# A change to a kernel

A Trainium2 kernel in raw Bass. Each change is traced through the code before it is run; then its result is given, and at the end why.

## The inputs

The reference program's inputs, by name, type and shape:

~~~text
x: float32 [32, 128, 128]
ctx_1024: float32 [32, 77, 128]
L0_xattn_Wq: float32 [128, 128]
L0_xattn_bq: float32 [128]
L0_xattn_Wk: float32 [128, 128]
L0_xattn_bk: float32 [128]
L0_xattn_Wv: float32 [128, 128]
L0_xattn_bv: float32 [128]
L0_xattn_Wo: float32 [128, 128]
L0_xattn_bo: float32 [128]
L0_ffn_Wg: float32 [8, 128]
L0_ffn_W1: float32 [8, 256, 128]
L0_ffn_b1: float32 [8, 256]
L0_ffn_W2: float32 [8, 256, 128]
L0_ffn_b2: float32 [8, 256]
L0_ffn_W3: float32 [8, 128, 256]
L0_ffn_b3: float32 [8, 128]
L1_xattn_Wq: float32 [128, 128]
L1_xattn_bq: float32 [128]
L1_xattn_Wk: float32 [128, 128]
L1_xattn_bk: float32 [128]
L1_xattn_Wv: float32 [128, 128]
L1_xattn_bv: float32 [128]
L1_xattn_Wp: float32 [128, 128]
L1_xattn_bp: float32 [128]
L1_ffn_rW: float32 [128, 8]
L1_ffn_rb: float32 [8]
L1_ffn_W1: float32 [8, 128, 512]
L1_ffn_b1: float32 [8, 512]
L1_ffn_W2: float32 [8, 512, 128]
L1_ffn_b2: float32 [8, 128]
L1_ffn_sW1: float32 [2, 128, 512]
L1_ffn_sb1: float32 [2, 512]
L1_ffn_sW2: float32 [2, 512, 128]
L1_ffn_sb2: float32 [2, 128]
~~~

## The kernel

This version passes the check below. Parts that the changes do not touch are left out, as marked.

~~~python
import numpy as np
import concourse.bass as bass
from concourse import mybir
from contextlib import ExitStack
F32 = mybir.dt.float32
F32R = mybir.dt.float32r
BF16 = mybir.dt.bfloat16
F16 = mybir.dt.float16
I32 = mybir.dt.int32
ALU = mybir.AluOpType
ACT = mybir.ActivationFunctionType
AX = mybir.AxisListType
P = 128
NT = 32
NK = 77
H = 16
DH = P // H
HG = 4
NG = H // HG
# ... lines 20 to 22 left out
NPAIR = NT * TOPK
# ... lines 24 to 42 left out
NTOK = NT * P
# ... lines 44 to 47 left out
NGRP = NT // GT
CT = GT
NCH = NT // CT
NPS = CT * TOPK
HALF = H // 2
SPAN = HALF * NK
NCK = -(-SPAN // P)
# ... lines 55 to 68 left out
K_REV = K_H4 + HG
# ... lines 70 to 80 left out
def constants():
# ... lines 82 to 90 left out
    c[:, K_H4:K_REV] = i[:, None] // DH % HG == np.arange(HG)
# ... lines 92 to 128 left out
def value_pieces():
    out = []
    for h in range(HALF):
        for c in range(NCK):
            f0, f1 = max(h * NK, c * P), min((h + 1) * NK, (c + 1) * P)
            if f0 < f1:
                b = 3 * (h // HG) + c - 2 * (h // HG)
                out.append((h, f0 - h * NK, f1 - h * NK, f0 - c * P, b * 32 + h % HG * DH))
# ... lines 137 to 143 left out
def spread_constants():
    c = np.zeros((P, D_N), np.float32)
    k, f = np.arange(P), np.arange(P)
    for t in range(GT):
        for b in range(6):
            for r in range(P):
                h = (P * chunk_of(b) + r) // NK
                if h // HG == b // 3:
                    at = (t * 6 + b) * 32 + t * HG + h % HG
                    c[r, [at, at + 16]] = 1.0
        src = 32 * (f // 32) + HG * t + f % 32 // DH
        c[:, D_X + t * P:D_X + (t + 1) * P] = k[:, None] == src[None, :]
    return c
def after(eng, sem, count):
    if isinstance(count, int) and count <= 0:
        return
    eng.wait_ge(sem, count)
# ... lines 161 to 177 left out
W_R1 = W_P1 + P
W_N = W_R1 + E
def build(nc, a, out):
    ctx = ExitStack()
    with ctx:
        sems = {}
        def S(name):
            if name not in sems:
                sems[name] = ctx.enter_context(nc.semaphore(name))
            return sems[name]
        def sb(name, shape, dt=F32):
            return ctx.enter_context(nc.sbuf_tensor(name, shape, dt))
        x_sb = sb("x_sb", [P, NT, P])
        xa = sb("xa", [P, NT, TOPK, ROW])
        ids = sb("ids", [P, NPAIR], I32)
        w_all = sb("w_all", [P, NWB * WMAX])
        w_blk = [w_all[:, i * WMAX:(i + 1) * WMAX] for i in range(NWB)]
        w_sh = sb("w_sh", [P, WSC])
        sb2 = sb("sb2", [P, 1])
        cst = sb("cst", [P, K_N])
        wa = sb("wa", [P, W_N])
        wq0, wk0, wv0, wo0 = (wa[:, i:i + P] for i in (W_Q0, W_K0, W_V0, W_O0))
        wq1, wk1, wv1, wp1 = (wa[:, i:i + P] for i in (W_Q1, W_K1, W_V1, W_P1))
        wr = [wa[:, i:i + E] for i in (W_R0, W_R1)]
        qk_col = wa[:, 0:4]
        bias = sb("bias", [P, 6, P])
        rb = sb("rb", [P, E])
        tri = sb("tri", [P, P], BF16)
        pairm = sb("pairm", [P, P], BF16)
        same = sb("same", [P, P], BF16)
        ones_b = sb("ones_b", [P, 1], BF16)
        ones_row = sb("ones_row", [1, P])
        ones_3 = sb("ones_3", [3, NK], BF16)
        parts = sb("parts", [3, 3, P], BF16)
        rest = sb("rest", [3, P])
        bias_3 = sb("bias_3", [3, P], BF16)
        ident = cst[:, K_ID:K_TRI]
        warm = sb("warm", [P, P])
# ... lines 216 to 222 stand in the diff
        cxm = sb("cxm", [P, 3, GT * H])
        lent = [sb(f"lent{i}", [P, 1024])[:] for i in range(2)]
        lg = sb("lg", [P, NT, E])
        lg2 = sb("lg2", [P, CT, E])
        eqs = sb("eqs", [P, CT, E])
        top = sb("top", [P, TOPK, CT])
        first = sb("first", [P, TOPK, CT])
        high_ = [sb(f"high{i}", [P, CT], I32) for i in range(2)]
        oh = sb("oh", [P, NT, TOPK, E], BF16)
        delta = [sb(f"delta{i}", [P, CT]) for i in range(2)]
        exd = [sb(f"exd{i}", [P, CT]) for i in range(2)]
        wsum = sb("wsum", [P, CT])
        gate = [xa[:, :, c, P + 1:P + 2].rearrange("p t o -> p (t o)") for c in range(TOPK)]
        csum = sb("csum", [P, NCH, P], BF16)
        down_m = sb("down_m", [P, P], BF16)
        vals = sb("vals", [P, 3], BF16)
        left = sb("left", [P, NGRP])
        big = sb("big", [P, 1])
        odd = sb("odd", [P, 1])
        needs = sb("needs", [P, NGRP + 1], BF16)
        class_ = sb("class_", [P, NGRP], BF16)
        order_ = sb("order_", [P, 2 * NGRP])
        place = sb("place", [P, 1])
        halved = sb("halved", [P, 1])
        halves_ = sb("halves_", [P, 1], BF16)
        small_ = sb("small_", [P, 1])
        place1 = sb("place1", [P, 1])
        place2 = sb("place2", [P, 1])
        at1 = sb("at1", [P, NB], BF16)
        at2 = sb("at2", [P, NB], BF16)
        read_by = sb("read_by", [P, 1], BF16)
        late = sb("late", [P, 1], BF16)
        row_at = sb("row_at", [1, NB])
        upto = sb("upto", [1, NB])
        low = sb("low", [1, NYB])
        low_i = sb("low_i", [1, NYB], I32)
        e_i = sb("e_i", [1, 3, NB], I32)
        tail_i = sb("tail_i", [1, E], I32)
# ... lines 261 to 270 left out
        xeT_all = sb("xeT_all", [P, NT * P])
# ... lines 272 to 274 left out
        ctx_all = xeT_all[:, 0:NT * NK]
        dcst = xeT_all[:, NT * NK:NT * NK + D_N]
        pT = [[w[:] for w in ws] for ws in (wide, hS)]
        kblk = [[b[i][:].rearrange("p c n -> p (c n)")[:, k * HG * NK:(k + 1) * HG * NK]
# ... lines 279 to 293 left out
        quads = [ctx.enter_context(nc.psum_tensor(f"quad{i}", [P, 2048], F32)) for i in range(2)]
        pairs = [q[:, i * 1024:(i + 1) * 1024] for q in quads for i in range(2)]
        bank = [p[:, i * 512:(i + 1) * 512] for p in pairs for i in range(2)]
        nums_ = [p[:].rearrange("p (t c) -> p t c", t=GT) for p in pairs]
# ... lines 298 to 305 left out
        def value_stage(u):
            at = V_STAGE + u % 2 * GT * P
            return w_all[0:NK, at:at + GT * P]
        def kvm(g):
            return kvm_all[:, g * GT * KVC:(g + 1) * GT * KVC].rearrange("p (t c) -> p t c", t=GT)
        def unit_columns(n):
            return (3, NCK - 3)[n % 2] * P
# ... lines 313 to 343 left out
        def _(sp):
# ... lines 345 to 348 left out
            def contexts(t0, t1, name):
                sp.dma_start(ctx_all[:, t0 * NK:t1 * NK].rearrange("d (t k) -> d t k", k=NK),
# ... lines 351 to 365 left out
            contexts(NEARLY * GT, NT, f"ctx_in{NEARLY}")
            inputs(NEARLY * GT, NT, f"x_in{NEARLY}")
# ... lines 368 to 379 left out
            def routed(l):
# ... lines 381 to 388 left out
                def block_rows(u, r=None):
# ... lines 390 to 393 left out
                    if u == u0 + NFRONT:
                        sp.wait_ge(S(f"rows{l}"), TOPK * 16 * (NT - GT))
# ... lines 396 to 425 left out
                    if u + AHEAD < u1:
                        block_rows(u + AHEAD)
                    for g in range(G_READ):
                        if u - u0 == slots_for(g) + 1:
                            for k in range(NYB):
                                sp.wait_ge(S(f"y_out{k}"), landed(u0 + slots_for(g), k))
                            results(l, g)
                    for g in range(G_STORED if l else 0):
                        if u - u0 == slots_for(g) + 6:
                            sp.wait_ge(S("combined"), NGRP + g + 1)
                            stored_group(sp, g)
                    i = u - u1 + NYB
                    if l and i >= 0:
                        if i == 0:
                            sp.wait_ge(S("low_set"), 1)
                        counts.append(sp.value_load(low_i[0:1, i:i + 1], min_val=16, max_val=2 * 16 * 2 * NQ))
                if l:
                    for k in range(NYB):
                        sp.wait_ge(S(f"y_out{k}"), counts[k])
                    results(l, G_READ)
                for k in range(NYB):
                    sp.wait_ge(S(f"y_out{k}"), landed(u1, k))
                for g in range(G_READ + l, NGRP):
                    results(l, g)
            def results(l, g):
                for c, name in ((0, "low_in"), (1, "high_in")):
                    r = c * NTOK + g * GT * P
                    sp.dma_start(xa[:, GT * g:GT * (g + 1), c, 0:P],
                                 y_dram[l][r:r + GT * P, :].rearrange("(t p) d -> p t d", p=P))\
                        .then_inc(S(f"{name}{g}"), 16)
            routed(0)
            routed(1)
            sp.wait_ge(S("stored"), 16 * NGRP)
        @block.gpsimd
        def _(pool):
            g = nc.gpsimd
            g.memset(half4[:], -0.5).then_inc(S("pool_const"), 1)
            g.memset(ebase[:], float(np.exp(1.0))).then_inc(S("pool_const"), 1)
# ... lines 464 to 470 stand in the diff
            links = [0]
            def link(ins):
                links[0] += 1
                ins.then_inc(S("pool_link"), 1)
                pool.wait_ge(S("pool_link"), links[0])
            def inverse_std(l, w, name, u):
                pool.wait_ge(S(f"{name}_var"), NGRP * l + u + 1)
                if name == "ln" and l == 0:
                    after(pool, S("xn_ready0"), u)
                link(g.tensor_scalar(ve4[w][:], mv4[w][:, :, 1], EPS, None, ALU.add))
                link(g.tensor_tensor(rstd4[w][:], ve4[w][:], half4[:], ALU.pow))
                link(g.tensor_tensor(nmr4[w][:], mv4[w][:, :, 0], rstd4[w][:], ALU.mult))
                g.tensor_scalar(nmr4[w][:], nmr4[w][:], -1.0, None, ALU.mult).then_inc(S(f"{name}_norm"), 1)
            def gate_exp(l, c):
                k = NCH * l + c
                pool.wait_ge(S("delta"), k + 1)
                if k == 0:
                    pool.wait_ge(S("ids_in"), 16)
                hi, ts = high_[c % 2], slice(c * CT, (c + 1) * CT)
                to = ids[:].rearrange("p (t c) -> p t c", c=TOPK)
                for i, op in ((0, ALU.add), (1, ALU.subtract)):
                    g.tensor_tensor(xa[:, ts, i, P].bitcast(I32), to[:, ts, i], hi[:], op).then_inc(S("ids_set"), 1)
                g.tensor_tensor(exd[c % 2][:], ebase[:], delta[c % 2][:], ALU.pow).then_inc(S("gexp"), 1)
            def scatter(l, c, a_, b):
                pool.wait_ge(S("slots"), NCH * l + c + 1)
                pool.wait_ge(S("ids_set"), TOPK * (NCH * l + c + 1))
                if l == 1:
                    pool.wait_ge(S("xe_ready1"), 2 * (c + 1))
                for j in range(a_, b):
                    i = NPS * c + j
                    g.indirect_dma_start(xs_dram[l], bass.IndirectOffsetOnAxis(ap=slot_i[:, i:i + 1], axis=0),
                                         xa[:, GT * c + j // TOPK, j % TOPK, :], None)\
                        .then_inc(S("rows_last" if c == U_LAST else f"rows{l}"), 16)
            def attention0():
                def residual_bias(u):
                    pool.wait_ge(S("xn_ready0"), u + 1)
                    pool.wait_ge(S("bias0_ready"), 1)
                    xg = x_sb[:, GT * u:GT * (u + 1), :]
                    g.tensor_tensor(xg, xg, bias[:, 0, :].unsqueeze(1).to_broadcast([P, GT, P]), ALU.add)\
                        .then_inc(S("x_bias0"), 1)
                def keys(u):
                    pool.wait_ge(S("kf_ready"), u + 1)
                    after(pool, S("s_done"), GT * (u - 1))
                    for t in range(GT):
                        last = g.tensor_tensor(kblk[u % 2][t].rearrange("p (h k) -> p h k", h=HG),
                                               kf4[:, t * NK:(t + 1) * NK].unsqueeze(1).to_broadcast([P, HG, NK]),
                                               cst[:, K_H4:K_REV].unsqueeze(2).to_broadcast([P, HG, NK]), ALU.mult)
                    last.then_inc(S("kblk_ready"), 1)
                for v in range(-1, NGRP):
# ... lines 520 to 531 left out
                    if v == -1:
                        g.tensor_copy(kvm_all[:].rearrange("p (t c) -> p t c", t=NT)[:, :, P + H:KVC],
                                      cst[:, K_H16:K_H4].unsqueeze(1).to_broadcast([P, NT, H])).then_inc(S("kvm_const"), 1)
# ... lines 535 to 577 left out
            def rows_sorted(l):
                pool.wait_ge(S("xs_padded"), 16 * (l + 1) * E)
                pool.wait_ge(S(f"rows{l}"), TOPK * 16 * (NT - GT))
# ... lines 581 to 589 left out
        def _(act):
# ... lines 591 to 598 left out
            act.wait_ge(S("pool_const"), 7)
# ... lines 600 to 605 left out
            def keep_input(u):
                act.wait_ge(S("lne_norm"), u + 1)
                for t in range(GT):
                    last = normed(1, t, xa[:, GT * u + t, :, 0:P],
                                  x_sb[:, GT * u + t, :].unsqueeze(1).to_broadcast([P, TOPK, P]))
# ... lines 611 to 618 left out
            def context_values(g):
                act.wait_ge(S("cx_vals"), g + 1)
                copy_out(kvm(g)[0:NK, :, 0:P], bank[2 + g % 2][0:NK, :].rearrange("k (t d) -> k t d", t=GT))\
                    .then_inc(S("cx_v"), 1)
            def context_exp(g):
                act.wait_ge(S("cx_sub"), g + 1)
                s_.activation(cxk[g][0:NK, :], cxk[g][0:NK, :], ACT.Exp).then_inc(S("cx_exp"), 1)
            def attention0():
                def exps(T, gs):
                    for gr in gs:
                        G = NG * T + gr
                        act.wait_ge(S("t_done"), G + 1)
                        after(act, S("pvn_done"), T - 1)
                        n = unit_columns(gr)
                        s_.activation(pT[T % 2][gr][:, 0:n], bank[4 + gr % 2][:, 0:n], ACT.Exp, scale=SCALE)\
# ... lines 634 to 646 left out
                def key_features(u):
                    act.wait_ge(S("k_done"), u + 1)
                    after(act, S("kblk_ready"), u)
                    s_.activation(kf4[:], bank[7][:, 0:GT * NK], ACT.Identity, bias=qk_col[:, 1:2])\
                        .then_inc(S("kf_ready"), 1)
                def values_kept(u):
# ... lines 653 to 656 left out
                    copy_out(value_stage(u), bank[7 if u else 5][0:NK, :]).then_inc(S("v_kept"), 1)
# ... lines 658 to 669 left out
                for T in range(-GT, NT):
# ... lines 671 to 820 left out
        def _(dve):
            v = nc.vector
            links = [0]
            def link(ins):
                links[0] += 1
                ins.then_inc(S("route"), 1)
                dve.wait_ge(S("route"), links[0])
            def choose(l, c, k):
                ts = slice(c * CT, (c + 1) * CT)
                def over_e(ap):
                    return ap.unsqueeze(2).to_broadcast([P, CT, E])
                rev = cst[:, K_REV:K_BASE].unsqueeze(1).to_broadcast([P, CT, E])
# ... lines 833 to 838 left out
                link(v.reduce_max(top[:, k, :], src, AX.X))
                link(v.tensor_tensor(eqs[:], src, over_e(top[:, k, :]), ALU.is_equal))
                link(v.tensor_tensor(eqs[:], eqs[:], rev, ALU.mult))
                link(v.reduce_max(first[:, k, :], eqs[:], AX.X))
                link(v.tensor_tensor(oh[:, ts, k, :], rev, over_e(first[:, k, :]), ALU.is_equal))
                if k == 1:
                    after(dve, S("gexp"), NCH * l + c - 1)
                    link(v.tensor_tensor(delta[c % 2][:], top[:, 1, :], top[:, 0, :], ALU.subtract))
                    link(v.tensor_tensor(top[:, 0, :], first[:, 0, :], first[:, 1, :], ALU.is_lt))
                    v.tensor_scalar(high_[c % 2][:], top[:, 0, :], float(NTOK), None, ALU.mult).then_inc(S("delta"), 1)
            def sums(l, c):
                n = NPS * E
                dve.wait_ge(S("colsum"), NCH * l + c + 1)
                v.tensor_copy(csum[0:n, c, :], rank_bank(l)[0:n, 0:1].to_broadcast([n, P])).then_inc(S("csum"), 1)
# ... lines 853 to 861 left out
            def slots(l, c):
# ... lines 863 to 866 left out
                link(v.tensor_tensor(posn[:, 0:n, :], rank_bank(l)[:, 0:n * E].rearrange("p (c e) -> p c e", e=E),
                                     cst[:, K_BASE:K_DOWN].unsqueeze(1).to_broadcast([P, n, E]), ALU.add))
                link(v.tensor_tensor(posn[:, 0:n, :], posn[:, 0:n, :], oh[:, ts, :, :].rearrange("p t c e -> p (t c) e"),
                                     ALU.mult))
                link(v.reduce_sum(slot[:, 0:n], posn[:, 0:n, :], AX.X))
# ... lines 872 to 876 left out
            def list_classes(l):
                dve.wait_ge(S("counts"), l + 1)
                link(v.tensor_tensor(left[:], list_bank(l)[:, E:E + NGRP], cst[:, K_LEV:K_LEV + 1].to_broadcast([P, NGRP]),
                                     ALU.subtract))
                link(v.tensor_single_scalar(big[:], left[:, NGRP - 1:NGRP], float(P), ALU.is_gt))
                link(v.scalar_tensor_tensor(needs[:, 1:NGRP + 1], left[:], 0.0, big[:].to_broadcast([P, NGRP]),
                                            ALU.is_gt, ALU.mult))
                v.scalar_tensor_tensor(odd[:], left[:, NGRP - 1:NGRP], 0.0, big[:], ALU.is_gt, ALU.subtract)
                v.tensor_tensor(class_[:], needs[:, 1:NGRP + 1], needs[:, 0:NGRP], ALU.subtract)
                v.tensor_single_scalar(late[:], left[:, NGRP - 2:NGRP - 1], float(BLK), ALU.is_lt)
                v.tensor_single_scalar(read_by[:], left[:, G_READ:G_READ + 1], 0.0, ALU.is_gt).then_inc(S("list_made"), 1)
            def list_halves(l):
# ... lines 889 to 893 left out
                link(v.reduce_sum(place[:], order_[:], AX.X))
# ... lines 895 to 898 left out
                link(v.tensor_tensor(at1[:], cst[:, K_BIGS:K_SMALLS], place[:].to_broadcast([P, NB]), ALU.is_equal))
            def list_slots(l):
# ... lines 901 to 904 left out
                v.tensor_tensor(at2[:], cst[:, K_SMALLS:K_SPARE], place2[:].to_broadcast([P, NB]), ALU.is_equal)
# ... lines 906 to 917 left out
            def low_counts():
                need = list_bank(1)[0:1, 64 + 3 * NB:64 + 4 * NB]
                link(v.tensor_tensor(upto[:], need, cst[0:1, K_AFTER:K_N], ALU.mult))
                link(v.reduce_max(low[:], upto[:].rearrange("p (j k) -> p k j", k=NYB), AX.X))
                v.tensor_scalar(low_i[:], low[:], 16.0, None, ALU.max).then_inc(S("low_set"), 1)
            def routed(l):
# ... lines 924 to 939 left out
                def outputs(u):
# ... lines 941 to 944 left out
                    v.tensor_tensor(y, down_bank(u)[:, 0:n * P].rearrange("p (t d) -> p t d", t=n),
                                    w_blk[u % NWB][:, ycol:ycol + P].unsqueeze(1).to_broadcast([P, n, P]), ALU.add)\
                        .then_inc(S("y_sum"), 1)
                    if l == 1:
                        dve.wait_ge(S("y_sum"), u + 1)
                        v.tensor_tensor(y, y, xr[u % NXR][:, 0:n, P + 1:P + 2].to_broadcast([P, n, P]), ALU.mult)\
# ... lines 951 to 1005 left out
                xg = x_sb[:, GT * g:GT * (g + 1), :]
                v.tensor_tensor(xg, xg, xa[:, GT * g:GT * (g + 1), c, 0:P], ALU.add).then_inc(S(done), 1)
            def moments(l, w, name, u):
                for t in range(GT):
                    last = v.bn_stats(bns[w][:, t, :], x_sb[:, GT * u + t, :])
                link(last)
                if name == "ln" and l == 0:
                    after(dve, S("ln_norm"), u)
                for t in range(GT):
                    last = v.bn_aggr(mv4[w][:, t, :], bns[w][:, t, :])
                last.then_inc(S(f"{name}_var"), 1)
            def heads(ap):
                return ap.rearrange("p (h d) -> p h d", d=DH)
            def context_shift(g):
                k = heads(bank[g % 2][0:NK, :])
                dve.wait_ge(S("cx_keys"), g + 1)
                after(dve, S("cx_sub"), g)
                link(v.reduce_max(cxm[0:NK, 0, :], k, AX.X))
                v.tensor_tensor(heads(cxk[g][0:NK, :]), k, cxm[0:NK, 0, :].unsqueeze(2).to_broadcast([NK, GT * H, DH]),
                                ALU.subtract).then_inc(S("cx_sub"), 1)
            def context_soft(g, step):
                cx = heads(cxk[g][0:NK, :])
                if step == 0:
                    dve.wait_ge(S("cx_exp"), g + 1)
                    after(dve, S("cx_soft"), g)
                    link(v.reduce_sum(cxm[0:NK, 1, :], cx, AX.X))
                if step == 1:
                    link(v.reciprocal(cxm[0:NK, 2, :], cxm[0:NK, 1, :]))
                if step == 2:
                    v.tensor_tensor(cx, cx, cxm[0:NK, 2, :].unsqueeze(2).to_broadcast([NK, GT * H, DH]), ALU.mult)\
                        .then_inc(S("cx_soft"), 1)
            def context_kept(g):
                got = pairs[3][:].rearrange("p (b c) -> p b c", b=2)[:, :, 0:2 * (P + 1)]\
                    .rearrange("p b (t c) -> p b t c", t=2)
                kv = kvm(g).rearrange("p (b t) c -> p b t c", b=2)
                dve.wait_ge(S("kvp_done"), g + 1)
                v.tensor_tensor(kv[:, :, :, 0:P], got[:, :, :, 0:P],
                                cst[:, K_BD:K_H16].unsqueeze(1).unsqueeze(1).to_broadcast([P, 2, 2, P]), ALU.mult)
                v.tensor_tensor(kv[:, :, :, P:P + H],
# ... lines 1045 to 1060 stand in the diff
                    dve.wait_ge(S("nd_kept"), GT * u + t + 1)
                    before = nd[:, 1, 0:P] if t == 1 else rden[:]
                    link(v.tensor_tensor(rden[:], before, nd[:, 1, t * P:(t + 1) * P], ALU.add))
                def inverse_sums(u):
                    add_sums(u, 3)
                    v.reciprocal(rden[:], rden[:]).then_inc(S("rden"), 1)
                def logits(u):
                    dve.wait_ge(S("logit_done0"), u + 1)
                    v.tensor_copy(lg[:, GT * u:GT * (u + 1), :], bank[logit_bank(u)][:, 0:GT * E].rearrange("p (t e) -> p t e", e=E))\
                        .then_inc(S("lg_ready"), 1)
                    dve.wait_ge(S("lg_ready"), u + 1)
                def output(u):
                    dve.wait_ge(S("rdx_done"), u + 1)
                    v.tensor_tensor(oT0, nd[:, u % 2 * 2, :], bank[rdx_bank(u)][:], ALU.mult).then_inc(S("o_ready0"), 1)
                def residual(u):
                    dve.wait_ge(S("proj_done0"), u + 1)
                    dve.wait_ge(S("x_bias0"), u + 1)
                    v.tensor_tensor(tiles(u), tiles(u), bank[proj_bank(u)][:].rearrange("p (t d) -> p t d", t=GT), ALU.add)\
                        .then_inc(S("x_added0"), 1)
                    dve.wait_ge(S("x_added0"), u + 1)
                def first_window(v_, s):
                    if s == 0 and live(v_ - 3):
                        gates(0, v_ - 3)
                    if s == 2 and live(v_ - 1):
                        output(v_ - 1)
                    if s == 3 and live(v_ - 1):
                        residual(v_ - 1)
                def second_window(v_, s):
                    if s == 0 and live(v_ - 3):
                        slots(0, v_ - 3)
                    if s == 0 and live(v_ - 1):
                        inverse_sums(v_ - 1)
                    if s == 3 and live(v_ - 1):
                        moments(0, 1, "lne", v_ - 1)
                    if s == (3 if v_ < 0 else 1) and live(v_ + 2):
                        dve.wait_ge(S(f"x_in{min(v_ + 2, NEARLY)}"), 16)
                        moments(0, 0, "ln", v_ + 2)
                    if s == 1 and live(v_ - 2):
                        logits(v_ - 2)
                    if s == 2 and live(v_ - 2):
                        choose(0, v_ - 2, 0)
                        choose(0, v_ - 2, 1)
                    if s == 3 and live(v_ - 2):
                        sums(0, v_ - 2)
                    if s > 1 and live(v_):
                        add_sums(v_, s - 1)
                def key_bias():
                    b = bias[0:3, 3, :]
                    v.memset(ones_3[:], 1.0)
                    link(v.tensor_copy(parts[:, 0, :], b))
                    link(v.tensor_tensor(rest[:], b, parts[:, 0, :], ALU.subtract))
                    link(v.tensor_copy(parts[:, 1, :], rest[:]))
                    link(v.tensor_tensor(rest[:], rest[:], parts[:, 1, :], ALU.subtract))
                    link(v.tensor_copy(parts[:, 2, :], rest[:]))
                    for k in range(3):
                        link(v.tensor_tensor(parts[:, k, :], parts[:, k, :], cst[0:3, K_ID + k:K_ID + k + 1].to_broadcast([3, P]),
                                             ALU.mult))
                    link(v.tensor_tensor(bias_3[:], parts[:, 0, :], parts[:, 1, :], ALU.add))
                    v.tensor_tensor(bias_3[:], bias_3[:], parts[:, 2, :], ALU.add).then_inc(S("bias0_ready"), 1)
                link(v.memset(warm[:], 0.0))
                dve.wait_ge(S("x_in0"), 16)
                moments(0, 0, "ln", 0)
                dve.wait_ge(S("cst_in"), 16)
                v.memset(ones_b[:], 1.0).then_inc(S("dve_const"), 1)
                link(v.memset(needs[:, 0:1], 0.0))
                v.tensor_copy(tri[:], cst[:, K_TRI:K_PAIR]).then_inc(S("dve_const"), 1)
                v.tensor_copy(pairm[:], cst[:, K_PAIR:K_SAME]).then_inc(S("dve_const"), 1)
                v.tensor_copy(same[:], cst[:, K_SAME:K_BD]).then_inc(S("dve_const"), 1)
                v.tensor_copy(down_m[:], cst[:, K_DOWN:K_LEV]).then_inc(S("dve_const"), 1)
                v.tensor_copy(vals[:], cst[:, K_VAL:K_BIGS]).then_inc(S("dve_const"), 1)
                dve.wait_ge(S("head_in"), 16)
                v.tensor_copy(rden[:], qk_col[:, 2:3].to_broadcast([P, P])).then_inc(S("bv_wide"), 1)
                dve.wait_ge(S("kvm_const"), 1)
# ... lines 1134 to 1143 stand in the diff
                        dve.wait_ge(S("bias_in0"), 32)
                        v.tensor_tensor(bias[:, 0, :], bank[6][:, 0:P], bias[:, 1, :], ALU.add)\
                            .then_inc(S("bias0_ready"), 1)
                    if T == 2:
                        key_bias()
                inverse_sums(U_LAST)
                gates(0, U_LAST - 2)
                slots(0, U_LAST - 2)
                output(U_LAST)
                v.tensor_copy(rden[:], qk_col[:, 3:4].to_broadcast([P, P])).then_inc(S("bv_wide"), 1)
                residual(U_LAST)
                moments(0, 1, "lne", U_LAST)
                logits(U_LAST - 1)
                choose(0, U_LAST - 1, 0)
                choose(0, U_LAST - 1, 1)
                sums(0, U_LAST - 1)
                context_shift(0)
                gates(0, U_LAST - 1)
                slots(0, U_LAST - 1)
                context_shift(1)
                logits(U_LAST)
                choose(0, U_LAST, 0)
                choose(0, U_LAST, 1)
                sums(0, U_LAST)
                context_shift(2)
                region_tails(0)
                list_classes(0)
                gates(0, U_LAST)
                slots(0, U_LAST)
                list_halves(0)
                context_shift(3)
                list_slots(0)
                list_rows(0)
                context_shift(4)
                dve.wait_ge(S("bv_done"), 2)
                dve.wait_ge(S("bias_in1"), 16 * 3)
                v.tensor_tensor(bias[:, 5, :], bank[5][:, 0:P], bias[:, 5, :], ALU.add).then_inc(S("bias1_ready"), 1)
                for g in range(5, NGRP):
# ... lines 1182 to 1187 left out
            def over_d(ap):
                return ap.unsqueeze(2).to_broadcast([P, GT * H, DH])
# ... lines 1190 to 1203 left out
            def with_bias(u):
                dve.wait_ge(S("xn_ready1"), u + 1)
                v.tensor_tensor(tiles(u), tiles(u), bias[:, 5, :].unsqueeze(1).to_broadcast([P, GT, P]), ALU.add)\
                    .then_inc(S("x_bias1"), 1)
            def query(u):
                dve.wait_ge(S("q1_done"), u + 1)
                link(v.tensor_tensor(qb4.rearrange("p (t d) -> p t d", t=GT),
                                     line_bank("query", u)[:].rearrange("p (t d) -> p t d", t=GT),
                                     bias[:, 2, :].unsqueeze(1).to_broadcast([P, GT, P]), ALU.add))
                link(v.reduce_max(fmax4[:], heads(qb4), AX.X))
                v.tensor_tensor(heads(qb4), heads(qb4), over_d(fmax4[:]), ALU.subtract).then_inc(S("f_sub"), 1)
# ... lines 1215 to 1221 left out
            def logits(u):
                dve.wait_ge(S("logit_done1"), u + 1)
                v.tensor_tensor(lg[:, GT * u:GT * (u + 1), :],
                                line_bank("logits", u)[:, 0:GT * E].rearrange("p (t e) -> p t e", e=E),
                                rb[:].unsqueeze(1).to_broadcast([P, GT, E]), ALU.add).then_inc(S("lg_ready"), 1)
                dve.wait_ge(S("lg_ready"), NGRP + u + 1)
            def output(u, steps=(0, 1)):
                def by_tile(ap):
                    return ap.rearrange("p (t h d) -> p t h d", t=GT, d=DH)
                def over(a, b):
                    return frec4[:, :, a:b].unsqueeze(3).to_broadcast([P, GT, H, DH])
# ... lines 1233 to 1294 left out
        def _(pe):
# ... lines 1296 to 1298 left out
            def turn(out_, in_):
                return nc.tensor.transpose(out_, in_, ident)
# ... lines 1301 to 1333 left out
                for k, (by1, by2) in enumerate(((vals[:, 0:1], vals[:, 0:1]), (vals[:, 1:2], vals[:, 2:3]),
                                                (ones_b[:], ones_b[:]), (read_by[:], read_by[:]),
                                                (late[:], late[:]))):
                    o_ = list_bank(l)[0:1, 64 + k * NB:64 + (k + 1) * NB]
                    mm(o_, by1, at1[:], start=True, stop=False)
                    last = mm(o_, by2, at2[:], start=False, stop=True)
                last.then_inc(S("list_summed"), 1)
            def context_values(g):
                after(pe, S("cx_v"), g - 1)
                for t in range(GT):
                    at = (GT * g + t) * NK
                    last = one(bank[2 + g % 2][0:NK, t * P:(t + 1) * P], ctx_all[:, at:at + NK], wv1)
                last.then_inc(S("cx_vals"), 1)
            def context_keys(g):
                after(pe, S("cx_sub"), g - 1)
                if g == 0:
                    pe.wait_ge(S("bias0_ready"), 2)
                mm(bank[g % 2][0:NK, :], ones_3[:], bias_3[:].unsqueeze(1).to_broadcast([3, GT, P]), start=True, stop=False)
                for t in range(GT):
                    at = (GT * g + t) * NK
                    last = mm(bank[g % 2][0:NK, t * P:(t + 1) * P], ctx_all[:, at:at + NK], wk1,
                              start=False, stop=(t == GT - 1))
                last.then_inc(S("cx_keys"), 1)
            def context_product(g):
                pe.wait_ge(S("cx_soft"), g + 1)
                after(pe, S("kvm_ready"), g)
                for t in range(GT):
                    at = t // 2 * 512 + t % 2 * (P + 1)
                    last = one(pairs[3][:, at:at + P + 1], cxk[g][0:NK, t * P:(t + 1) * P],
                               kvm(g)[0:NK, t, 0:P + 1])
                last.then_inc(S("kvp_done"), 1)
            def attention0():
                def tile(ap, t):
                    return ap[:, t * P:(t + 1) * P]
                def busy(n, reps, b=3):
                    for _ in range(n):
                        one(bank[b][:, 0:reps * P], warm[:], warm[:].unsqueeze(1).to_broadcast([P, reps, P]))
                def score(T):
                    u, t = divmod(T, GT)
# ... lines 1373 to 1379 stand in the diff
                    last.then_inc(S("s_done"), 1)
# ... lines 1381 to 1392 stand in the diff
                    return tile(pT[T % 2][gr // 2 * 2 + c // 3], c % 3)
                def weighted(T):
                    u, t = divmod(T, GT)
                    pe.wait_ge(S("exp_done"), NG * (T + 1))
                    if t == 0:
                        pe.wait_ge(S("vm_ready"), vm_count(u + 1))
                        if u == 0:
                            pe.wait_ge(S("vm_ready_a"), 16 * NVA)
                    for i in range(3):
                        for gr in range(NG):
                            r = slice(32 * gr, 32 * gr + 32)
                            at = (gr * 3 + i) * 32
                            last = mm(weighted_at[r, u % 2, :], vm(u, t)[:, at:at + 32], weights_of(T, gr, i),
                                      start=(i == 0), stop=(i == 2))
                    last.then_inc(S("pvn_done"), 1)
                def summed(T):
                    u, t = divmod(T, GT)
                    if T == 0:
                        pe.wait_ge(S("dcst_in"), 16)
                    pe.wait_ge(S("exp_done"), NG * (T + 1))
                    for i in range(3):
                        for gr in range(NG):
                            r = slice(32 * gr, 32 * gr + 32)
                            at = (t * 6 + gr % 2 * 3 + i) * 32
                            mm(weighted_at[r, 1 - u % 2, :], dcst[:, at:at + 32], weights_of(T, gr, i), start=(i == 0), stop=(i == 2))
                def logits(u):
                    pe.wait_ge(S("xeT_ready0"), u + 1)
                    for t in range(GT):
                        last = one(bank[logit_bank(u)][:, t * E:(t + 1) * E], tile(xeT0, t), wr[0])
                    last.then_inc(S("logit_done0"), 1)
                def expand(u):
                    pe.wait_ge(S("rden"), u + 1)
                    if u != U_LAST:
                        after(pe, S("lg_ready"), u)
                    for t in range(GT):
                        last = one(tile(bank[rdx_bank(u)], t), dcst[:, D_X + t * P:D_X + (t + 1) * P], rden[:])
                    last.then_inc(S("rdx_done"), 1)
                def kept_turned(u):
# ... lines 1431 to 1433 left out
                    for t in range(GT):
                        last = turn(tile(bank[kept_bank(u)], t), xa[:, GT * u + t, 0, 0:P])
                    last.then_inc(S("xeT_done0"), 1)
                def keys(u):
                    after(pe, S("qT_ready"), u)
                    if u == 0:
                        pe.wait_ge(S("head_in"), 16)
                    pe.wait_ge(S(f"ctx_in{min(u, NEARLY)}"), 16)
                    one(bank[7][:, 0:GT * NK], wk0, ctx_all[:, u * GT * NK:(u + 1) * GT * NK])\
                        .then_inc(S("k_done"), 1)
                def values(u):
                    pe.wait_ge(S("kf_ready"), u + 1)
                    if u == 0:
                        pe.wait_ge(S("wa_in"), 16)
                    for t in range(GT):
                        at = (GT * u + t) * NK
                        last = one(tile(bank[7 if u else 5], t)[0:NK, :], ctx_all[:, at:at + NK], wv0)
                    last.then_inc(S("v_done"), 1)
                def input_turned(u):
                    if u == 0:
                        pe.wait_ge(S("cst_in"), 16)
                    else:
                        pe.wait_ge(S("v_kept"), u + 1)
                    for t in range(GT):
                        if u == 0 and t < GT - 1:
                            pe.wait_ge(S("xn_tile"), t + 1)
                        else:
                            pe.wait_ge(S("xn_ready0"), u + 1)
                        last = turn(tile(bank[7], t), tile(xn0, t))
                    last.then_inc(S("xnT_done0"), 1)
                def query(u):
                    pe.wait_ge(S("xnT_ready0"), u + 1)
                    one(bank[7][:], wq0, xnT0).then_inc(S("q_done0"), 1)
                def project(u):
                    pe.wait_ge(S("o_ready0"), u + 1)
                    for t in range(GT):
                        last = one(tile(bank[proj_bank(u)], t), tile(oT0, t), wo0)
                    last.then_inc(S("proj_done0"), 1)
                pe.wait_ge(S("route"), 1)
                busy(3, 4)
                for T in range(-GT, NT):
# ... lines 1475 to 1482 stand in the diff
                        busy(1, 4, 6)
                    if s == 1 and live(v - 2):
                        logits(v - 2)
                    if s == 2 and live(v + 1):
                        input_turned(v + 1)
# ... lines 1488 to 1493 stand in the diff
                        busy(1, 4, 6)
                    if s == 0 and live(v + 1):
                        keys(v + 1)
                    if s == 1 and live(v + 1):
                        values(v + 1)
                    if s == 2 and live(v - 1):
                        project(v - 1)
                    if T == -2:
                        busy(1, 2)
                    if s == 2 and live(v + 1):
                        query(v + 1)
                    if T == -2:
                        busy(1, 2)
                    if s == 3 and live(v - 2):
                        ranks(0, v - 2)
                    if live(v):
                        summed(T)
                        weighted(T)
                    if s == 0 and live(v - 2):
                        kept_turned(v - 2)
                    if s == 1 and live(v - 1):
                        expand(v - 1)
                    if T == -3:
                        pe.wait_ge(S("bv_wide"), 1)
                        one(bank[6][:, 0:P], rden[:], wo0).then_inc(S("bv_done"), 1)
# ... lines 1519 to 1525 stand in the diff
                project(U_LAST)
                logits(U_LAST - 1)
                context_keys(1)
                context_values(0)
                context_values(1)
                column_sums(0, U_LAST - 1)
                ranks(0, U_LAST - 1)
                kept_turned(U_LAST)
                context_values(2)
                logits(U_LAST)
                context_keys(2)
                context_values(3)
                pe.wait_ge(S("slots"), U_LAST)
                column_sums(0, U_LAST)
                ranks(0, U_LAST)
                pe.wait_ge(S("bv_wide"), 2)
                one(bank[5][:, 0:P], rden[:], wp1).then_inc(S("bv_done"), 1)
                list_order(0)
                context_keys(3)
                list_smalls(0)
                context_values(4)
                list_found(0)
                for g in range(4, NGRP):
                    context_keys(g)
                    if live(g + 1):
                        context_values(g + 1)
            def routed(l):
                nc_ = (NC0, NC1)[l]
                nu = UP // P
                u0, u1 = l * NB, (l + 1) * NB
                def h_count(u):
                    return NC0 * NB * l + nc_ * (u - u0)
                def turn_x(u):
                    pe.wait_ge(S(f"xr_in{u % NXR}"), 16 * (u // NXR + 1))
                    after(pe, S("xT_ready"), u)
                    if l == 0:
                        after(pe, S("y_sum"), u - 3)
                    for t in range(tiles_of(u)):
                        last = turn(rows_bank(u)[:, t * P:(t + 1) * P], xr[u % NXR][:, t, 0:P])
# ... lines 1565 to 1616 left out
            def tile(ap, t):
                return ap[:, t * P:(t + 1) * P]
# ... lines 1619 to 1640 left out
            def shared_turn(u):
# ... lines 1642 to 1644 left out
                for t in range(GT):
                    last = turn(tile(bank[7], t), tile(yS[u % 2], t))
                last.then_inc(S("sT_done"), 1)
            def turns(to, src, name):
                for t in range(GT):
                    last = turn(tile(to, t), src(t))
# ... lines 1651 to 1755 left out
def kernel(**inputs):
# ... lines 1757 to 1777 left out
    pp, tt, cc = np.ogrid[:P, :NT, :TOPK]
# ... lines 1779 to 1790 left out
    out = nc.dram_tensor("out", (NT, P, P), F32, kind="ExternalOutput").ap()
# ... lines 1792 to 1794 left out
~~~

## The check

Each version is built for the chip and then run in the instruction-level simulator with its race detector on. The run must end, and the outputs must be finite and agree with the reference within bounds. A version can fail by a data race, a semaphore race, a deadlock, NaN or inf, wrong values, a read of memory that it has not written, or a refusal by the build. The simulator fills memory that was never written with NaN and refuses most reads of bytes that still belong to an earlier tile.

## Change 1, to the kernel above

~~~diff
--- before.py
+++ after.py
@@ -216,7 +216,7 @@
         kvm_all = sb("kvm_all", [P, NT * KVC])
         wide = [sb(f"wide{g}", [P, 512]) for g in range(NG)]
         smax = sb("smax", [P, H])
-        sm = sb("sm", [P, SPAN + NCK * P])
+        sm = sb("sm", [P, 2, NCK * P])
         kf4 = sb("kf4", [P, GT * NK])
         rden = sb("rden", [P, P])
         nd = sb("nd", [P, 3, GT * P])
@@ -464,7 +464,7 @@
             g.memset(ones_row[:], 1.0).then_inc(S("pool_const"), 1)
             g.memset(mark[:], 0.0).then_inc(S("sorted"), 1)
             g.memset(w_all[:, 0:2 * GT * VB], 0.0).then_inc(S("pool_const"), 1)
-            g.memset(sm[:, 2 * SPAN:SPAN + NCK * P], 0.0).then_inc(S("pool_const"), 1)
+            g.memset(sm[:, :, SPAN:NCK * P], 0.0).then_inc(S("pool_const"), 1)
             for i in range(2):
                 g.memset(kvm_all[:].rearrange("p (t c) -> p t c", t=NT)[:, i::2, P:P + 1], 1.0).then_inc(S("pool_const"), 1)
             pool.wait_ge(S("pool_const"), 7)
@@ -1045,16 +1045,18 @@
                                 cst[:, K_H16:K_H4].unsqueeze(1).unsqueeze(1).to_broadcast([P, 2, 2, H]),
                                 got[:, :, :, P:P + 1].to_broadcast([P, 2, 2, H]), ALU.mult).then_inc(S("kvm_ready"), 1)
             def attention0():
-                scores = quads[0][:].rearrange("q (b c) -> q b c", b=NG)[:, :, 0:HG * NK]\
-                    .rearrange("q b (h k) -> q b h k", h=HG)
-                maxima = smax[:].rearrange("q (b h) -> q b h", b=NG)
-                def score_max(T):
+                def scores(ab):
+                    return pairs[ab].rearrange("q (b c) -> q b c", b=2)[:, :, 0:HG * NK]\
+                        .rearrange("q b (h k) -> q b h k", h=HG)
+                def maxima(ab):
+                    return smax[:, ab * HALF:(ab + 1) * HALF].rearrange("q (b h) -> q b h", b=2)
+                def score_max(T, ab):
                     dve.wait_ge(S("s_done"), T + 1)
-                    link(v.reduce_max(maxima, scores, AX.X))
-                def score_sub(T):
-                    after(dve, S("t_done"), NG * T)
-                    v.tensor_tensor(sm[:, 0:2 * SPAN].rearrange("q (b h k) -> q b h k", b=NG, k=NK), scores,
-                                    maxima.unsqueeze(3).to_broadcast([P, NG, HG, NK]), ALU.subtract).then_inc(S("s_sub"), 1)
+                    link(v.reduce_max(maxima(ab), scores(ab), AX.X))
+                def score_sub(T, ab):
+                    after(dve, S("t_done"), NG * (T - 1) + 2 * ab + 2)
+                    v.tensor_tensor(sm[:, ab, 0:SPAN].rearrange("q (b h k) -> q b h k", b=2, k=NK), scores(ab),
+                                    maxima(ab).unsqueeze(3).to_broadcast([P, 2, HG, NK]), ALU.subtract).then_inc(S("s_sub"), 1)
                 def tiles(u):
                     return x_sb[:, GT * u:GT * (u + 1), :]
                 def add_sums(u, t):
@@ -1134,10 +1136,12 @@
                 for T in range(-GT, NT):
                     v_, s = divmod(T, GT)
                     if live(v_):
-                        score_max(T)
+                        score_max(T, 0)
+                        score_sub(T, 0)
                     first_window(v_, s)
                     if live(v_):
-                        score_sub(T)
+                        score_max(T, 1)
+                        score_sub(T, 1)
                     second_window(v_, s)
                     if T == -2:
                         dve.wait_ge(S("bv_done"), 1)
@@ -1373,7 +1377,7 @@
                     if t == 0:
                         pe.wait_ge(S("qT_ready"), u + 1)
                         pe.wait_ge(S("kblk_ready"), u + 1)
-                    after(pe, S("s_sub"), T)
+                    after(pe, S("s_sub"), 2 * T)
                     for gr in range(NG):
                         r = slice(32 * gr, 32 * gr + 32)
                         last = one(bank[gr][:, 0:HG * NK], tile(qT4[u % 2], t)[r, :], kblk[u % 2][t][r, :])
@@ -1381,12 +1385,12 @@
                 def turns(T, gs):
                     for gr in gs:
                         G = NG * T + gr
-                        pe.wait_ge(S("s_sub"), T + 1)
+                        pe.wait_ge(S("s_sub"), 2 * T + gr // 2 + 1)
                         after(pe, S("exp_done"), G - 1)
                         if gr == 1:
                             after(pe, S("nd_kept"), T)
                         for i in range(unit_columns(gr) // P):
-                            last = turn(tile(bank[4 + gr % 2], i), tile(sm[:, gr // 2 * SPAN:], 3 * (gr % 2) + i))
+                            last = turn(tile(bank[4 + gr % 2], i), tile(sm[:, gr // 2, :], 3 * (gr % 2) + i))
                         last.then_inc(S("t_done"), 1)
                 def weights_of(T, gr, i):
                     c = chunk_of(3 * (gr % 2) + i)
@@ -1475,8 +1479,6 @@
                     v, s = divmod(T, GT)
                     if T == -3:
                         busy(1, 2)
-                    if 0 <= T + 1 < NT:
-                        score(T + 1)
                     if live(v):
                         turns(T, (0, 1))
                     if T in (0, 1):
@@ -1488,6 +1490,8 @@
                     if s == 3 and live(v - 2):
                         after(pe, S("x_added0"), v)
                         column_sums(0, v - 2)
+                    if 0 <= T + 1 < NT:
+                        score(T + 1)
                     if live(v):
                         turns(T, (2, 3))
                     if T in (0, 1):
@@ -1519,7 +1523,7 @@
                         pe.wait_ge(S("dve_const"), 6)
                         busy(1, 2)
                 expand(U_LAST)
-                pe.wait_ge(S("s_sub"), NT)
+                pe.wait_ge(S("s_sub"), 2 * NT)
                 pe.wait_ge(S("bias_in0"), 32)
                 context_keys(0)
                 kept_turned(U_LAST - 1)
~~~

### Trace

1. The diff, in order.
- `sm` becomes `[P, 2, NCK * P]`.
- The Pool memset of `sm` covers the tail of both halves and still increments `pool_const` once.
- `scores`, `maxima`, `score_max` and `score_sub` take a half `ab`: PSUM pairs 0 and 1 (banks 0-1, 2-3), halves of `smax`, `s_sub` twice per tile, and a new `t_done` count.
- The DVE loop runs max and sub of half 0 before `first_window`, and half 1 after it.
- PE `score` waits `s_sub` at `2 * T`.
- PE `turns` waits `2 * T + gr // 2 + 1` and reads `sm[:, gr // 2, :]`.
- `score(T + 1)` moves from the head of the PE trip to just before `turns(T, (2, 3))`.
- After the loop the wait becomes `2 * NT`.

2. Shapes of `sm`. H = 16 gives HALF = 8, SPAN = 616, NCK = 5 and NCK*P = 640. The old width is 1256 columns, the new one 1280, which is 96 bytes more per partition. `turns` takes chunk `3 * (gr % 2) + i`: three chunks for even `gr` (0-2) and two for odd `gr` (3, 4, as `unit_columns` is 256). Chunk 4 ends at 640, inside a half. `score_sub` writes 0..615 and the memset writes 616..639 of each half. Every column read has a writer under the new name.

3. Do the 24 tail columns change values? Formerly the first half's tail held scores of head 8; now it holds zeros, whose exp is 1. In `spread_constants`, chunk 4 with r >= 104 gives `h = (512 + 104)//77 = 8`, so `h // HG == 2`, never `b // 3`, and the weight is zero. `value_pieces` clips at `(h + 1) * NK` with h < 8, and the blocks `vm(u, t)` are zeroed by the `w_all` memset. The tail contributes nothing and is finite.

4. Is the memset ordered before the PE read? Pool does `pool.wait_ge(S("pool_const"), 7)`, and the count is still seven (half4, ebase, ones_row, w_all, sm, two kvm). Only later does Pool increment `kblk_ready`, for which `score(0)` waits. Then come `s_done`, `s_sub` and `turns`. The chain is complete for the first half's newly zeroed tail as well.

5. Operands. `pairs[ab]` is a 1024-column slice; `b=2` gives steps of 512, cut to 308, then `[P, 2, 4, 77]`. `maxima(ab)` is `smax[:, 8ab:8ab+8]` as `[P, 2, 4]`. The subtract has one PSUM input, one SBUF input broadcast on the last axis, and an SBUF fp32 output of 2*4*77 = 616. The Trainium skill's PSUM page allows a VectorE instruction one tensor input from PSUM, which this keeps. The Pool memset touches SBUF only.

6. Can `score_sub` overwrite `sm` that PE still turns? The wait is `NG * (T - 1) + 2 * ab + 2`.
- T = 0: -2 and 0, both skipped, and nothing has been read yet.
- T = 1: 2 and 4. `t_done` 2 means units 0, 1 of tile 0, which read half 0; 4 means units 2, 3, which read half 1.
- T = 31: 122 and 124.
One increment follows the last transpose of each unit, PE issues units in order 0, 1, 2, 3, and the skill's TensorE page states that matmuls complete in program order. The counts are exact.

7. Can `turns` read before the subtract? At T = 0 the waits are 1, 1, 2, 2; at T = 31 they are 63, 63, 64, 64. DVE alone increments `s_sub`, half 0 then half 1, in strict FIFO. Increment 2T+1 is half 0 of T, and 2T+2 is half 1. This matches.

8. Can `score(T + 1)` overwrite banks 0-3 under a DVE read? It waits `s_sub >= 2T + 2`, so both subtracts of T are finished, and each follows a linked `reduce_max`. Banks 2-3 are now read by DVE while PE runs `turns(T, (0, 1))`, but those write banks 4 and 5. Between them PE runs `logits`, `input_turned` (bank 7) or `column_sums`, and at T = 0 and 1 `busy` on bank 6. The lines defining `logit_bank` and the column-sum bank are left out. Other PE work such as `kept_turned` already overlapped DVE score reads.

9. Is `smax` half 0 rewritten under a read? `score_max(T + 1, 0)` waits `s_done >= T + 2`, and `score(T + 1)` waited for both subtracts of T. Ordered through PE.

10. Can the new order lock? DVE trip T needs `s_done` T+1, given in PE trip T-1, then `t_done` 4(T-1)+2 from before that score, then `first_window`, then `t_done` 4T from `turns(T-1, (2, 3))`. PE trip T before `score(T + 1)` needs `s_sub` 2T+1, which comes before `first_window`.
The tight case is s = 3, where `after(pe, S("x_added0"), v)` precedes `column_sums` and now also precedes the score. For T = 7, v = 1: `x_added0 >= 1` comes from `residual(0)` in `first_window` of the same trip, which needs `proj_done0` 1 from `project(0)` in PE trip 6, plus the Pool bias. DVE needs nothing from PE trip 7 to reach it. Then `score_sub(7, 1)` needs `t_done` 28, from trip 6. No cycle.

11. s = 2: `project(v - 1)` waits `o_ready0` from `output` in `first_window` of the same T, needing `rdx_done` from `expand` at s = 1. `project` stands after the score in PE order, and the score needs `first_window` anyway. s = 1: `logits(v - 2)` needs `xeT_ready0`, from `kept_turned` at s = 0 through ACT. `input_turned` at s = 2 needs `v_kept` from `values` at s = 1. None depends on `score(T + 1)` in the printed lines.

12. ACT: `exps` for units 2, 3 waits `t_done`, while `turns` for unit 2 needs `exp_done >= 4T + 1`, given by unit 0 already turned. `turns` unit 1 needs `nd_kept >= T`, from an earlier tile. The score between the units needs DVE sub 1, whose waits do not include ACT work of the current tile's units 2, 3, and at s = 3 also `qT_ready` and `kblk_ready`.

13. Edges. At T = -1 no turns run, and `score(0)` waits `qT_ready` 1 and `kblk_ready` 1 from `query(0)` at T = -2 and `keys(0)` at T = -4. `busy` at T = -3 and -2 writes bank 3 before that. At T = 31 no score is issued; the final wait is 64 = 2 * 32, reached, before `context_keys(0)` reuses bank 0. Pool `keys(u)` waits `s_done`, whose count per tile is unchanged.

14. Weighing. The riskiest new access is the half-0 subtract into `sm` while PE may still turn the other half; `after(dve, S("t_done"), NG * (T - 1) + 2 * ab + 2)` closes it exactly. The moved score is closed by `2 * T`. What remains is left-out lines that might use `sm`, `s_sub` or banks 0-3. The printed lines point to a pass.

Verdict before the run: it passes the check (chance of passing: 86 in 100).

### Result

The version passed the check. It also gave the right result on a Trainium2 chip.

## Why change 1 passed

A near version produced NaN or inf:

~~~text
NonfiniteError: quad1 has 3072 nan elements, 9.375%
~~~

From that version to this one:

~~~diff
--- before.py
+++ after.py
@@ -217,5 +217,5 @@
         wide = [sb(f"wide{g}", [P, 512]) for g in range(NG)]
         smax = sb("smax", [P, H])
-        sm = sb("sm", [P, SPAN + NCK * P])
+        sm = sb("sm", [P, 2, NCK * P])
         kf4 = sb("kf4", [P, GT * NK])
         rden = sb("rden", [P, P])
@@ -465,5 +465,5 @@
             g.memset(mark[:], 0.0).then_inc(S("sorted"), 1)
             g.memset(w_all[:, 0:2 * GT * VB], 0.0).then_inc(S("pool_const"), 1)
-            g.memset(sm[:, 2 * SPAN:SPAN + NCK * P], 0.0).then_inc(S("pool_const"), 1)
+            g.memset(sm[:, :, SPAN:NCK * P], 0.0).then_inc(S("pool_const"), 1)
             for i in range(2):
                 g.memset(kvm_all[:].rearrange("p (t c) -> p t c", t=NT)[:, i::2, P:P + 1], 1.0).then_inc(S("pool_const"), 1)
@@ -1056,7 +1056,5 @@
                 def score_sub(T, ab):
                     after(dve, S("t_done"), NG * (T - 1) + 2 * ab + 2)
-                    if ab == 1 and T > 0:
-                        dve.wait_ge(S("t_done"), NG * T)
-                    v.tensor_tensor(sm[:, ab * SPAN:(ab + 1) * SPAN].rearrange("q (b h k) -> q b h k", b=2, k=NK), scores(ab),
+                    v.tensor_tensor(sm[:, ab, 0:SPAN].rearrange("q (b h k) -> q b h k", b=2, k=NK), scores(ab),
                                     maxima(ab).unsqueeze(3).to_broadcast([P, 2, HG, NK]), ALU.subtract).then_inc(S("s_sub"), 1)
                 def tiles(u):
@@ -1393,5 +1391,5 @@
                             after(pe, S("nd_kept"), T)
                         for i in range(unit_columns(gr) // P):
-                            last = turn(tile(bank[4 + gr % 2], i), tile(sm[:, gr // 2 * SPAN:], 3 * (gr % 2) + i))
+                            last = turn(tile(bank[4 + gr % 2], i), tile(sm[:, gr // 2, :], 3 * (gr % 2) + i))
                         last.then_inc(S("t_done"), 1)
                 def weights_of(T, gr, i):
~~~

`turns` takes five 128-column chunks per half, 640 columns, while `score_sub` writes SPAN = 616. Chunk 4, turned in unit gr = 1, therefore needs 24 columns beyond half 0's scores, and that turn now waits only for `2 * T + gr // 2 + 1`, half 0's subtract. `tile(sm[:, gr // 2, :], 3 * (gr % 2) + i)` keeps those columns inside half 0's own 640, and `g.memset(sm[:, :, SPAN:NCK * P], 0.0)` fills them.

In the near version half 1 began at column 616, so chunk 4 (512..639) read half 1's first 24 columns. At T = 0 `score_sub(0, 1)` need not have run, and the memset covered only 1232..1255. Those bytes were NaN. Turned, 24 columns become 24 partitions by 128 columns, 3072 elements; bank 5's two-chunk unit holds 128 * 256 = 32768, and 3072 of that is 9.375%. The message names quad1, which holds bank 5; the reader is likely the exp of unit 1.

The removed `dve.wait_ge(S("t_done"), NG * T)` repeated the count that `NG * (T - 1) + 2 * ab + 2` gives for ab = 1. The kernel before the change had the same overlap, protected by one subtract of both halves and `T + 1`. The rule comes from the code and the check's NaN fill.

The trace in hindsight. The forecast was right. Steps 2 to 4 decided it: every chunk stays inside its half, the 24 tail columns are zeroed and unweighted, and the memset precedes the turn. Step 14 ranked the overwrite of `sm` as riskiest; the near run shows the tail read was.

Step 10 is false in "For T = 7, v = 1: `x_added0 >= 1`": column_sums there needs `live(v - 2)`, that is group -1. The first such trip is T = 11, v = 2, needing `x_added0` 2 from `residual(1)`, fed by `project(1)` in trip 10; there `score_sub(11, 1)` needs `t_done` 44. No cycle follows there either.

Steps 3, 8, 11 and 12 rested partly on left-out lines (`chunk_of`, `logit_bank`, ACT loop). The pass settles those doubts for the check.

To carry over. When one producer step is split into halves with separate semaphore counts, recount the columns each consumer reads in padded chunks: a read running past its half needs bytes that its own, earlier wait covers.
